# A change to a kernel

A Trainium2 kernel in Tile for eight cores. Each change is traced through the code before it is run; then its result is given, and at the end why.

## The inputs

From the reference program:

~~~python
kernel_name = 'mk_flamingo_gated_d1_seqx_r2_54b98f'
~~~

The reference program's inputs, by name, type and shape, before any split over the cores:

~~~text
x: bfloat16 [32, 256, 512]
ctx_1024: bfloat16 [32, 256, 512]
g_xattn: bfloat16 [1]
g_ffn: bfloat16 [1]
L0_xattn_Wq: bfloat16 [512, 512]
L0_xattn_bq: bfloat16 [512]
L0_xattn_Wk: bfloat16 [512, 512]
L0_xattn_bk: bfloat16 [512]
L0_xattn_Wv: bfloat16 [512, 512]
L0_xattn_bv: bfloat16 [512]
L0_xattn_Wo: bfloat16 [512, 512]
L0_xattn_bo: bfloat16 [512]
L0_ffn_clip_x: bfloat16 [1]
L0_ffn_clip_down: bfloat16 [1]
L0_ffn_w_gate: bfloat16 [1408, 512]
L0_ffn_w_up: bfloat16 [1408, 512]
L0_ffn_w_down: bfloat16 [512, 1408]
~~~

## The kernel

This version passes the check below. Lines that stand in the diff are not repeated here, as marked.

~~~python
from contextlib import ExitStack
import ml_dtypes
import numpy as np
import concourse.bass as bass
from concourse import mybir
from concourse.replica_groups import get_dma_mask_from_physical, logical_to_physical_core_id
F32 = mybir.dt.float32
BF16 = mybir.dt.bfloat16
AF = mybir.ActivationFunctionType
ALU = mybir.AluOpType
AX = mybir.AxisListType
ENG = mybir.EngineType
MAGIC = 12582912.0
GROUPS = [list(range(8))]
ALL = ("core_a", "core_b", "hbm")
WG, WU, WL, WD, SC, SDB, BLOB = 0, 512, 1024, 1408, 2112, 2120, 2248
def input_shard_spec():
    return {
        "x": (ALL, None, None),
        "ctx_1024": (ALL, None, None),
        "L0_ffn_w_gate": (ALL, None),
        "L0_ffn_w_up": (ALL, None),
        "L0_ffn_w_down": (ALL, None),
    }
def _const_table():
    t = np.zeros((128, 128 + 128 + 6), np.float32)
    t[:, :128] = np.eye(128)
    for q in range(96):
        for r in range(8):
            t[q, 128 + r * 16 + q % 16] = 1.0
        t[q, 256 + q // 16] = 1.0
    return t
def kernel(tc, ins, outs):
    nc = tc.nc
    out = outs[0][:, :, :]
    ins = {k: a[tuple(slice(None) for _ in a.shape)] for k, a in ins.items()}
    es = ExitStack()
# ... lines 38 to 100 stand in the diff
    gsrc = cst.tile([128, 4], BF16, name="gsrc")
    for k, n in enumerate(("g_xattn", "g_ffn", "L0_ffn_clip_x", "L0_ffn_clip_down")):
        nc.gpsimd.dma_start(gsrc[:, k : k + 1], ins[n].unsqueeze(0).broadcast_to([128, 1]))
    wg_sb = p1.tile([128, 512], BF16, name="wg_sb")
# ... lines 105 to 194 stand in the diff
        b, et = units[u]
        q0 = b * 256
        s = ps_s.tile([128, 2, 2, 256], F32, name="s")
        for kt in range(2):
            for j in range(2):
                r = 32 * (2 * jp + j)
                nc.tensor.matmul(
                    s[:, j, kt, :],
                    kT[r : r + 32, et, q0 + kt * 128 : q0 + kt * 128 + 128],
                    qT[r : r + 32, et, q0 : q0 + 256],
                    start=True, stop=True, tile_position=(r, 0),
                )
        pt = pp.tile([128, 2, 2, 256], BF16, name="pt", bufs=4)
        nc.scalar.activation(pt[:], s[:], AF.Exp, scale=SCALE)
        pts[u, jp] = pt
# ... lines 210 to 216 stand in the diff
                for j in range(4):
                    h = et * 4 + j
                    lhs = v[:, 2 * b + kt, h * 32 : h * 32 + 32] if part == 0 else ones_b[:]
                    nc.tensor.matmul(
                        o[32 * j : 32 * j + 32, part, :], lhs, pts[u, j // 2][:, j % 2, kt, :],
                        start=kt == 0, stop=kt == 1, tile_position=(0, 32 * j),
                    )
        return o
    def normalise(u, o):
        b, et = units[u]
        rl = pp.tile([128, 256], F32, name="rl", bufs=2)
        rr = pp.tile([128, 256], F32, name="rr", bufs=2)
        nc.scalar.activation(rl[:], o[:, 1, :], AF.Ln)
# ... lines 230 to 236 stand in the diff
        for et in range(4):
            nc.tensor.matmul(
                ps[:], oT[:, et, (t % 2) * 128 : (t % 2) * 128 + 128], wT["Wo"][:, et, :], start=et == 0, stop=et == 3
            )
        nc.vector.scalar_tensor_tensor(x2[:, t, :], ps[:], tgx, x2[:, t, :], ALU.mult, ALU.add)
    def ln2(b):
        mv, rs = layernorm_stats(x2[:, 2 * b : 2 * b + 2], 2, "2")
        y = raw.tile([128, 2, 512], F32, name="y", tag="raw")
        ys[b] = y
        for k, t in enumerate((2 * b, 2 * b + 1)):
            nc.vector.tensor_scalar(y[:, k, :], x2[:, t, :], mv[:, k, 0:1], rs[:, k : k + 1], ALU.subtract, ALU.mult)
            nc.vector.tensor_reduce(ymx[:, t : t + 1], y[:, k, :], AX.X, ALU.max, apply_absolute_value=True)
    units = [(b, et) for et in range(4) for b in range(2)] + [(b, et) for b in (2, 3) for et in range(4)]
    done = set()
    fills = []
    def run(name):
        while name not in done:
            n, f = fills.pop(0)
            f()
            done.add(n)
    def some(k):
        for _ in range(k):
            if fills:
# ... lines 260 to 311 stand in the diff
        nc.vector.tensor_reduce(mine[:], pt[:], AX.X, ALU.max)
        with tc.collective(replica_groups=GROUPS, shared_outs=[got[:]], sems=1) as cc:
            inc = cc.remote_dma_broadcast_einops(got[:], mine[:], remote_sem=cc.sems[0], repeat="R p f -> S p (R f)")
# ... lines 315 to 368 stand in the diff
    nc.vector.tensor_scalar(sh[:], pb[:], cld, None, ALU.mult)
# ... lines 370 to 390 stand in the diff
    nsem = 8
    with tc.collective(replica_groups=GROUPS, shared_outs=[recv[:]], sems=nsem) as cc:
        for arm in tc.SwitchCoreId([ENG.Pool, ENG.SP], n=128):
            rank = arm.logical % 8
            base = arm.logical - rank
            node = arm.node_id_4
            def phys(r):
                return logical_to_physical_core_id(base + r, node)
            if rank == 0:
                cc.wait_entry_barrier(synchronizes=[recv[:]])
                inc = sum(bin(get_dma_mask_from_physical(phys(r), int(arm))).count("1") for r in range(1, 8))
                for t in range(8):
                    cc.wait_inc(cc.sems[t], inc, acquire=[recv[:, t]])
                    nc.sync.dma_start(ov[t, :, 0, :], obuf[:, t, :])
                    nc.sync.dma_start(ov[t, :, 1:8, :], recv[:, t])
            else:
                me = int(arm)
                dst = phys(0)
                for t in range(8):
                    cc.remote_dma(
# ... lines 411 to 455 stand in the diff
        nc.vector.tensor_copy(blob[:, SDB : SDB + 128].bitcast(F32), pd[:])
        with tc.collective(replica_groups=GROUPS, shared_outs=[every[:]], sems=1) as cc:
            inc = cc.remote_dma_broadcast_einops(every[:], blob[:], remote_sem=cc.sems[0], repeat="R p f -> S p R f")
            cc.wait_inc(cc.sems[0], inc, acquire=[every[:]])
        for g in range(2):
            for c in range(3):
                o = WL + g * 48 + c * 16
                for ht in range(4):
                    nc.gpsimd.tensor_copy(
# ... lines 465 to 470 stand in the diff
        nc.vector.tensor_tensor(
            lm[:], jmask[0:96, :].rearrange("p (r j) -> p r j", r=8), es_f[0:96, :, 2:3].broadcast_to([96, 8, 16]), ALU.mult
        )
# ... lines 474 to 480 stand in the diff
~~~

## The check

Each version is built for the chip and then run in the instruction-level simulator with its race detector on. The run must end, and the outputs must be finite and agree with the reference within bounds. A version can fail by a data race, a semaphore race, a deadlock, NaN or inf, wrong values, a read of memory that it has not written, or a refusal by the build. The simulator fills memory that was never written with NaN and refuses most reads of bytes that still belong to an earlier tile. Tile gives a tile its slot at its first write; tiles of one tag take their slots in the order in which the code first writes them, while other ready work may be reordered; a deadlock over slots is found when the kernel is built.

## Change 1, to the kernel above

~~~diff
--- before.py
+++ after.py
@@ -38,63 +38,67 @@
     with es:
         _body(tc, nc, ins, out, es)
 def _body(tc, nc, ins, out, es):
-    es.enter_context(tc.manual_schedule(engines={ENG.PE, ENG.Activation}))
+    es.enter_context(tc.manual_schedule(engines={ENG.PE, ENG.Activation, ENG.DVE}))
     x_d = ins["x"].rearrange("b s d -> (b s) d")
     c_d = ins["ctx_1024"].rearrange("b s d -> (b s) d")
     es.enter_context(nc.allow_non_contiguous_dma("small bias loads"))
     es.enter_context(nc.allow_low_precision("bf16 matmul operands"))
     cst = es.enter_context(tc.tile_pool(name="cst", bufs=1))
-    nc.scalar.preload_act_table_set("natural_log_exp_and_others")
+    small = es.enter_context(tc.tile_pool(name="small", bufs=2))
+    wk = es.enter_context(tc.tile_pool(name="wk", bufs=2))
+    ps_mm = es.enter_context(tc.tile_pool(name="ps_mm", bufs=2, space=bass.MemoryType.PSUM))
+    ps_s = es.enter_context(tc.tile_pool(name="ps_s", bufs=2, space=bass.MemoryType.PSUM))
+    ps_o = es.enter_context(tc.tile_pool(name="ps_o", bufs=2, space=bass.MemoryType.PSUM))
     ident_b = cst.tile([128, 128], BF16, name="ident_b")
     tab = cst.tile([128, 262], F32, name="tab")
     ident_d = nc.inline_tensor(np.eye(128, dtype=ml_dtypes.bfloat16), name="ident_d")
     tab_d = nc.inline_tensor(_const_table(), name="tab_d")
-    nc.gpsimd.dma_start(ident_b[:], ident_d[:, :])
     ident_f = tab[:, 0:128]
     jmask = tab[:, 128:256]
     gmask = tab[:, 256:262]
     ones_b = cst.tile([128, 32], BF16, name="ones_b")
-    nc.vector.memset(ones_b[:], 1.0)
     ones_row = cst.tile([1, 128], F32, name="ones_row")
-    nc.vector.memset(ones_row[:], 1.0)
     eps_c = cst.tile([128, 1], F32, name="eps_c")
-    nc.vector.memset(eps_c[:], 1e-5)
     magic_c = cst.tile([128, 1], F32, name="magic_c")
-    nc.vector.memset(magic_c[:], MAGIC)
     every = cst.tile([128, 8, BLOB], BF16, name="every")
     wleft = cst.tile([128, 2, 3, 4, 128], BF16, name="wleft")
     x2 = cst.tile([128, 8, 512], F32, name="x2")
     sgs = cst.tile([128, 2, 11], F32, name="sgs")
     gates = cst.tile([128, 4], F32, name="gates")
-    small = es.enter_context(tc.tile_pool(name="small", bufs=2))
+    hbuf = cst.tile([128, 11, 1024], BF16, name="hbuf")
+    hmx = cst.tile([128, 22], F32, name="hmx")
+    ymx = cst.tile([128, 8], F32, name="ymx")
+    qT = cst.tile([128, 4, 1024], BF16, name="qT")
     ph1 = ExitStack()
     p1 = ph1.enter_context(tc.tile_pool(name="p1", bufs=1))
     ld = ph1.enter_context(tc.tile_pool(name="ld", bufs=2))
-    pp = ph1.enter_context(tc.tile_pool(name="pp", bufs=3))
-    ps_mm = ph1.enter_context(tc.tile_pool(name="ps_mm", bufs=2, space=bass.MemoryType.PSUM))
-    ps_s = ph1.enter_context(tc.tile_pool(name="ps_s", bufs=2, space=bass.MemoryType.PSUM))
-    ps_o = ph1.enter_context(tc.tile_pool(name="ps_o", bufs=2, space=bass.MemoryType.PSUM))
+    pp = ph1.enter_context(tc.tile_pool(name="pp", bufs=2))
     raw = ph1.enter_context(tc.tile_pool(name="raw", bufs=4))
     def raw_tile(name):
         return raw.tile([128, 4, 512], BF16, name=name, tag="raw")
     xv = x_d.rearrange("(t p) d -> p t d", p=128)
     x_h = [raw_tile("x0"), raw_tile("x1")]
-    cT = [p1.tile([128, 4, 512], BF16, name=f"cT{h}") for h in range(2)]
+    cT = p1.tile([128, 4, 1024], BF16, name="cT")
+    xT = p1.tile([128, 4, 1024], BF16, name="xT")
     wT = {n: p1.tile([128, 4, 512], BF16, name=f"T_{n}") for n in ("Wk", "Wq", "Wv", "Wo")}
-    def load_w(n):
-        nc.sync.dma_start_transpose(wT[n][:], ins["L0_xattn_" + n])
+    def load_w(n, r0, r1):
+        nc.sync.dma_start_transpose(wT[n][:, :, r0:r1], ins["L0_xattn_" + n][r0:r1, :])
+    def load_c(r0, r1):
+        nc.sync.dma_start_transpose(cT[:, :, r0:r1], c_d[r0:r1, :])
     nc.scalar.dma_start(x_h[0][:, 0:2], xv[:, 0:2])
     nc.scalar.dma_start(x_h[0][:, 2:4], xv[:, 2:4])
-    load_w("Wk")
-    nc.sync.dma_start_transpose(cT[0][:], c_d[0:512, :])
-    load_w("Wq")
-    load_w("Wv")
-    nc.sync.dma_start_transpose(cT[1][:], c_d[512:1024, :])
-    load_w("Wo")
+    nc.gpsimd.dma_start(ident_b[:], ident_d[:, :])
     bias = {}
-    for n in ("bq", "bk"):
+    for n in ("bk", "bq"):
         bias[n] = cst.tile([128, 4], BF16, name=f"sb_{n}")
         nc.gpsimd.dma_start(bias[n][:], ins["L0_xattn_" + n].rearrange("(t p) -> p t", p=128))
+    load_w("Wk", 0, 128)
+    load_c(0, 256)
+    load_w("Wq", 0, 128)
+    load_c(256, 512)
+    load_w("Wv", 0, 512)
+    load_w("Wk", 128, 512)
+    load_w("Wq", 128, 512)
     for n in ("bv", "bo"):
         bias[n] = cst.tile([128, 512], BF16, name=f"sb_{n}")
         nc.gpsimd.dma_start(bias[n][:], ins["L0_xattn_" + n].unsqueeze(0).broadcast_to([128, 512]))
@@ -105,90 +109,94 @@
     wu_sb = p1.tile([128, 512], BF16, name="wu_sb")
     wl_sb = p1.tile([96, 512], BF16, name="wl_sb")
     wd_sb = p1.tile([64, 1408], BF16, name="wd_sb")
-    nc.scalar.dma_start(x_h[1][:], xv[:, 4:8])
+    nc.sync.dma_start(x_h[1][:], xv[:, 4:8])
+    load_c(512, 1024)
     nc.sync.dma_start(wg_sb[:], ins["L0_ffn_w_gate"][0:128, :])
     nc.sync.dma_start(wu_sb[:], ins["L0_ffn_w_up"][0:128, :])
     nc.sync.dma_start(wl_sb[0:48, :], ins["L0_ffn_w_gate"][128:176, :])
     nc.sync.dma_start(wl_sb[48:96, :], ins["L0_ffn_w_up"][128:176, :])
     nc.sync.dma_start(wd_sb[:], ins["L0_ffn_w_down"][:, :])
+    load_w("Wo", 0, 512)
     nc.sync.dma_start(tab[:], tab_d[:, :])
-    gf = small.tile([128, 4], F32, name="gf")
-    nc.scalar.activation(gf[:, 0:2], gsrc[:, 0:2], AF.Exp, scale=2.0)
-    nc.scalar.activation(gf[:, 2:4], gsrc[:, 2:4], AF.Exp, scale=-1.0)
-    nc.vector.tensor_scalar(gf[:], gf[:], 1.0, None, ALU.add)
-    gr = small.tile([128, 4], F32, name="gr")
-    nc.vector.reciprocal(gr[:], gf[:])
-    nc.vector.tensor_scalar(gates[:, 0:2], gr[:, 0:2], -2.0, 1.0, ALU.mult, ALU.add)
-    nc.vector.tensor_scalar(gates[:, 2:4], gr[:, 2:4], 1.0 / 127.0, None, ALU.mult)
+    nc.scalar.preload_act_table_set("natural_log_exp_and_others")
+    nc.vector.memset(eps_c[:], 1e-5)
+    nc.vector.memset(ones_b[:], 1.0)
+    nc.vector.memset(ones_row[:], 1.0)
+    nc.vector.memset(magic_c[:], MAGIC)
+    tgbo = p1.tile([128, 512], F32, name="tgbo")
     tgx, tgf, clx, cld = (gates[:, k : k + 1] for k in range(4))
+    def make_gates():
+        gf = small.tile([128, 4], F32, name="gf")
+        nc.scalar.activation(gf[:, 0:2], gsrc[:, 0:2], AF.Exp, scale=2.0)
+        nc.scalar.activation(gf[:, 2:4], gsrc[:, 2:4], AF.Exp, scale=-1.0)
+        nc.vector.tensor_scalar(gf[:], gf[:], 1.0, None, ALU.add)
+        gr = small.tile([128, 4], F32, name="gr")
+        nc.vector.reciprocal(gr[:], gf[:])
+        nc.vector.tensor_scalar(gates[:, 0:2], gr[:, 0:2], -2.0, 1.0, ALU.mult, ALU.add)
+        nc.vector.tensor_scalar(gates[:, 2:4], gr[:, 2:4], 1.0 / 127.0, None, ALU.mult)
+        nc.gpsimd.tensor_scalar(tgbo[:], bias["bo"][:], tgx, None, ALU.mult)
+        for t in range(8):
+            nc.gpsimd.tensor_tensor(x2[:, t, :], x_h[t // 4][:, t % 4, :], tgbo[:], ALU.add)
     def layernorm_stats(src, nt, tag):
         st = small.tile([128, nt, 6], F32, name="st" + tag)
         mv = small.tile([128, nt, 2], F32, name="mv" + tag)
         for t in range(nt):
             nc.vector.bn_stats(st[:, t, :], src[:, t, :])
+        for t in range(nt):
             nc.vector.bn_aggr(mv[:, t, :], st[:, t, :])
         lnv = small.tile([128, nt], F32, name="lnv" + tag)
         rs = small.tile([128, nt], F32, name="rs" + tag)
         nc.scalar.activation(lnv[:], mv[:, :, 1], AF.Ln, bias=eps_c[:])
         nc.scalar.activation(rs[:], lnv[:], AF.Exp, scale=-0.5)
         return mv, rs
-    trp = ph1.enter_context(tc.tile_pool(name="trp", bufs=2))
-    xT = [None, None]
-    qT = cst.tile([128, 4, 1024], BF16, name="qT")
     kT = p1.tile([128, 4, 1024], BF16, name="kT")
     v = p1.tile([128, 8, 512], BF16, name="v")
-    def transpose_rows(src, dst, ntile, eng):
-        for d2 in range(2):
-            ps = ps_mm.tile([128, 2, 128 * ntile], BF16, name="tp", tag="mm")
-            for k in range(2):
-                for t in range(ntile):
-                    nc.tensor.transpose(
-                        ps[:, k, 128 * t : 128 * t + 128],
-                        src[:, t, (2 * d2 + k) * 128 : (2 * d2 + k) * 128 + 128],
-                        ident_b[:],
-                    )
-            dv = dst[:, 2 * d2 : 2 * d2 + 2, :]
-            if eng == "v":
-                nc.vector.tensor_copy(dv, ps[:])
-            else:
-                nc.scalar.copy(dv, ps[:])
-    def proj_T(wt, src, dst, b, half, et, eng):
-        tok0 = 512 * half
-        ps = ps_mm.tile([128, 512], F32, name="pj", tag="mm")
+    def evac(eng, dst, ps):
+        if eng == "v":
+            nc.vector.tensor_copy(dst, ps)
+        else:
+            nc.scalar.copy(dst, ps)
+    xns = {}
+    def ln1(b):
+        src = x_h[b // 2][:, 2 * (b % 2) : 2 * (b % 2) + 2]
+        mv, rs = layernorm_stats(src, 2, "1")
+        xn = ld.tile([128, 2, 512], BF16, name="xn")
+        for t in range(2):
+            nc.vector.tensor_scalar(
+                xn[:, t, :], src[:, t, :], mv[:, t, 0:1], rs[:, t : t + 1], ALU.subtract, ALU.mult
+            )
+        xns[b] = xn
+    def xtr(b, eng):
+        ps = ps_mm.tile([128, 4, 256], BF16, name="tp", tag="mm")
+        for dt in range(4):
+            for t in range(2):
+                nc.tensor.transpose(
+                    ps[:, dt, 128 * t : 128 * t + 128], xns[b][:, t, dt * 128 : dt * 128 + 128], ident_b[:]
+                )
+        evac(eng, xT[:, :, b * 256 : b * 256 + 256], ps[:])
+    def proj(n, src, dst, b, et, tok0, ntok, eng):
+        ps = ps_mm.tile([128, ntok], F32, name="pj", tag="mm")
         for dt in range(4):
             nc.tensor.matmul(
-                ps[:], wt[:, dt, et * 128 : et * 128 + 128], src[:, dt, :], start=dt == 0, stop=dt == 3,
+                ps[:], wT[n][:, dt, et * 128 : et * 128 + 128], src[:, dt, tok0 : tok0 + ntok],
+                start=dt == 0, stop=dt == 3,
             )
+        dv = dst[:, et, tok0 : tok0 + ntok]
         if eng == "v":
-            nc.vector.tensor_scalar(dst[:, et, tok0 : tok0 + 512], ps[:], b[:, et : et + 1], None, ALU.add)
+            nc.vector.tensor_scalar(dv, ps[:], b[:, et : et + 1], None, ALU.add)
         else:
-            nc.scalar.activation(dst[:, et, tok0 : tok0 + 512], ps[:], AF.Identity, bias=b[:, et : et + 1])
-    def proj_k(half, et, eng="v"):
-        proj_T(wT["Wk"], cT[half], kT, bias["bk"], half, et, eng)
-    def proj_q(half, et, eng="v"):
-        proj_T(wT["Wq"], xT[half], qT, bias["bq"], half, et, eng)
+            nc.scalar.activation(dv, ps[:], AF.Identity, bias=b[:, et : et + 1])
+    def proj_k(et, tok0, ntok=512, eng="v"):
+        proj("Wk", cT, kT, bias["bk"], et, tok0, ntok, eng)
+    def proj_q(et, tok0, ntok=512, eng="v"):
+        proj("Wq", xT, qT, bias["bq"], et, tok0, ntok, eng)
     def proj_v(t):
         ps = ps_mm.tile([128, 512], F32, name="pv", tag="mm")
         for dt in range(4):
             nc.tensor.matmul(
-                ps[:], cT[t // 4][:, dt, (t % 4) * 128 : (t % 4) * 128 + 128], wT["Wv"][:, dt, :],
-                start=dt == 0, stop=dt == 3,
+                ps[:], cT[:, dt, t * 128 : t * 128 + 128], wT["Wv"][:, dt, :], start=dt == 0, stop=dt == 3,
             )
         nc.vector.tensor_tensor(v[:, t, :], ps[:], bias["bv"][:], ALU.add)
-    def ln1(half, eng):
-        t0 = 4 * half
-        mv, rs = layernorm_stats(x_h[half], 4, "1")
-        xn = ld.tile([128, 4, 512], BF16, name="xn")
-        for t in range(4):
-            nc.vector.tensor_scalar(
-                xn[:, t, :], x_h[half][:, t, :], mv[:, t, 0:1], rs[:, t : t + 1], ALU.subtract, ALU.mult
-            )
-        xT[half] = trp.tile([128, 4, 512], BF16, name="xT", tag="T")
-        return lambda: transpose_rows(xn[:, 0:4], xT[half], 4, eng)
-    tgbo = p1.tile([128, 512], F32, name="tgbo")
-    nc.vector.tensor_scalar(tgbo[:], bias["bo"][:], tgx, None, ALU.mult)
-    for t in range(8):
-        nc.gpsimd.tensor_tensor(x2[:, t, :], x_h[t // 4][:, t % 4, :], tgbo[:], ALU.add)
     SCALE = 1.0 / float(np.sqrt(32.0))
     pts, oTs = {}, {}
     def scores(u, jp):
@@ -210,7 +218,7 @@
     def weighted(u):
         b, et = units[u]
         if et == 0:
-            oTs[b] = pp.tile([128, 4, 256], BF16, name="oT", bufs=3)
+            oTs[b] = pp.tile([128, 4, 256], BF16, name="oT", bufs=2)
         o = ps_o.tile([128, 2, 256], F32, name="o")
         for part in range(2):
             for kt in range(2):
@@ -230,7 +238,6 @@
         nc.scalar.activation(rr[:], rl[:], AF.Exp, scale=-1.0)
         nc.vector.tensor_tensor(oTs[b][:, et, :], o[:, 0, :], rr[:], ALU.mult)
     ys = [None] * 4
-    ymx = cst.tile([128, 8], F32, name="ymx")
     def wo(t):
         ps = ps_mm.tile([128, 512], F32, name="po", tag="mm")
         oT = oTs[t // 2]
@@ -260,52 +267,68 @@
                 run(fills[0][0])
     def add(name, f, *a):
         fills.append((name, lambda: f(*a)))
-    add("x0", ln1(0, "s"))
-    add("k00", proj_k, 0, 0, "s")
-    add("q00", proj_q, 0, 0, "v")
+    ln1(0)
+    xtr(0, "s")
+    proj_k(0, 0, 256, "s")
+    proj_q(0, 0, 256, "v")
+    ln1(1)
+    scores(0, 0)
+    scores(0, 1)
+    xtr(1, "v")
+    proj_k(0, 256, 256)
+    proj_q(0, 256, 256)
+    make_gates()
+    fw, scales = ffn_weights(tc, nc, ps_mm, p1, small, wk, every, wleft, sgs, wg_sb, wu_sb, wl_sb, wd_sb,
+                     ident_f, jmask, gmask)
     for t in range(4):
         add(f"v{t}", proj_v, t)
     for et in range(1, 4):
-        add(f"k0{et}", proj_k, 0, et)
-        add(f"q0{et}", proj_q, 0, et)
-    run("q00")
-    add("x1", ln1(1, "v"))
+        add(f"k0{et}", proj_k, et, 0)
+        add(f"q0{et}", proj_q, et, 0)
+        if et < 3:
+            add(f"ln1{et}", ln1, et + 1)
+            add(f"xtr{et}", xtr, et + 1, "v")
     for et in range(4):
-        add(f"k1{et}", proj_k, 1, et)
-        add(f"q1{et}", proj_q, 1, et)
+        add(f"k1{et}", proj_k, et, 512)
+        add(f"q1{et}", proj_q, et, 512)
         if et == 0:
             for t in range(4, 8):
                 add(f"v{t}", proj_v, t)
-    fw = ffn_weights(tc, nc, ps_mm, p1, small, cst, every, wleft, sgs, wg_sb, wu_sb, wl_sb, wd_sb,
-                     ident_b, ident_f, jmask, gmask)
-    for k, f in enumerate(fw):
-        add(f"fw{k}", f)
-    scores(0, 0)
-    scores(0, 1)
     nu = len(units)
     for i in range(nu):
         b, et = units[i]
-        nfill = 2 if i < 8 else 1
+        nfill = 2 if i < 10 else 1
+        if i >= 2 and units[i - 2][1] == 3:
+            bb = units[i - 2][0]
+            for t in (2 * bb, 2 * bb + 1):
+                fills.insert(t % 2, (f"wo{t}", lambda t=t: wo(t)))
+            fills.insert(2, (f"ln{bb}", lambda bb=bb: ln2(bb)))
         some(nfill)
         if i + 1 < nu:
             b1, e1 = units[i + 1]
-            run(f"q{b1 // 2}{e1}")
+            if i:
+                run(f"q{b1 // 2}{e1}" if e1 or b1 > 1 else "v1")
             scores(i + 1, 0)
             some(nfill - 1)
             scores(i + 1, 1)
         run(f"v{2 * b + 1}")
+        if i >= 4 and fw:
+            fw.pop(0)()
         o = weighted(i)
         normalise(i, o)
-        if et == 3:
-            for t in (2 * b, 2 * b + 1):
-                fills.insert(t % 2, (f"wo{t}", lambda t=t: wo(t)))
-            fills.insert(2, (f"ln{b}", lambda b=b: ln2(b)))
+    while fw:
+        fw.pop(0)()
     while fills:
         some(1)
-    def allreduce_max(cols, ps_pool, tag):
+    wo(6)
+    wo(7)
+    ln2(3)
+    nc.scalar.preload_act_table_set("silu_and_others")
+    scales()
+    def allreduce_max(cols, tag):
         m = small.tile([128, 1], F32, name="m" + tag)
         nc.vector.tensor_reduce(m[:], cols, AX.X, ALU.max)
-        pt = ps_pool.tile([1, 128], F32, name="mt" + tag, tag="mm")
+        pt = ps_mm.tile([1, 128], F32, name="mt" + tag, tag="mm")
         nc.tensor.transpose(pt[:], m[:], ident_f)
         mine = cst.tile([1, 1], F32, name="mine" + tag)
         got = cst.tile([1, 8], F32, name="got" + tag)
@@ -315,54 +338,68 @@
             cc.wait_inc(cc.sems[0], inc, acquire=[got[:]])
         g = small.tile([1, 1], F32, name="g" + tag)
         nc.vector.tensor_reduce(g[:], got[:], AX.X, ALU.max)
-        pb = ps_pool.tile([128, 1], F32, name="pb" + tag, tag="mm")
+        pb = ps_mm.tile([128, 1], F32, name="pb" + tag, tag="mm")
         nc.tensor.matmul(pb[:], ones_row[:], g[:], start=True, stop=True)
         return pb
-    pb = allreduce_max(ymx[:], ps_mm, "x")
+    pb = allreduce_max(ymx[:], "x")
     sx = cst.tile([128, 1], F32, name="sx")
     ix = cst.tile([128, 1], F32, name="ix")
     nc.vector.tensor_scalar(sx[:], pb[:], clx, None, ALU.mult)
     nc.vector.reciprocal(ix[:], sx[:])
     nc.vector.tensor_scalar(sgs[:], sgs[:], sx[:], None, ALU.mult)
-    xqT = [qT[:, :, 0:512], qT[:, :, 512:1024]]
-    nc.scalar.preload_act_table_set("silu_and_others")
-    for half in range(2):
-        xq = ld.tile([128, 4, 512], BF16, name="xq", tag="xn")
-        for k in range(4):
-            t = 4 * half + k
-            ta = pp.tile([128, 512], F32, name="ta", bufs=2)
-            tb = pp.tile([128, 512], BF16, name="tb", bufs=2)
+    xqT = qT
+    xq_ps = {}
+    def quant_x(t):
+        ta = wk.tile([128, 512], F32, name="ta", tag="f", bufs=3)
+        xq = wk.tile([128, 512], BF16, name="xq")
+        if t % 2 == 0:
             nc.scalar.activation(ta[:], ys[t // 2][:, t % 2, :], AF.Identity, bias=magic_c[:], scale=ix[:])
-            nc.vector.tensor_scalar(tb[:], ta[:], MAGIC, 127.0, ALU.subtract, ALU.min)
-            nc.vector.tensor_scalar(xq[:, k, :], tb[:], -128.0, None, ALU.max)
-        transpose_rows(xq[:, 0:4], xqT[half], 4, "v")
+        else:
+            nc.gpsimd.tensor_scalar(ta[:], ys[t // 2][:, t % 2, :], ix[:], MAGIC, ALU.mult, ALU.add)
+        nc.vector.tensor_scalar(xq[:], ta[:], MAGIC, 127.0, ALU.subtract, ALU.min)
+        nc.vector.tensor_scalar(xq[:], xq[:], -128.0, None, ALU.max)
+        ps = ps_mm.tile([128, 4, 128], BF16, name="xqp", tag="mm")
+        for ht in range(4):
+            nc.tensor.transpose(ps[:, ht, :], xq[:, ht * 128 : ht * 128 + 128], ident_b[:])
+        xq_ps[t] = ps
+    def quant_x_evac(t):
+        evac("v" if t % 2 == 0 else "s", xqT[:, :, t * 128 : t * 128 + 128], xq_ps[t][:])
+    def gate_up(nt, c):
+        ps = ps_s.tile([128, 2, 512], F32, name="s")
+        for g in range(2):
+            for ht in range(4):
+                if c < 8:
+                    lhs = every[:, c, g * 512 + ht * 128 : g * 512 + ht * 128 + 128]
+                else:
+                    lhs = wleft[:, g, c - 8, ht, :]
+                nc.tensor.matmul(
+                    ps[:, g, :], lhs, xqT[:, ht, nt * 512 : nt * 512 + 512], start=ht == 0, stop=ht == 3
+                )
+        sil = wk.tile([128, 512], F32, name="sil", tag="f", bufs=3)
+        nc.scalar.activation(sil[:], ps[:, 0, :], AF.Silu, scale=sgs[:, 0, c : c + 1])
+        hv = hbuf[:, c, nt * 512 : nt * 512 + 512]
+        nc.vector.scalar_tensor_tensor(hv, ps[:, 1, :], sgs[:, 1, c : c + 1], sil[:], ALU.mult, ALU.mult)
+        k = nt * 11 + c
+        nc.vector.tensor_reduce(hmx[:, k : k + 1], hv, AX.X, ALU.max, apply_absolute_value=True)
+    for t in range(4):
+        quant_x(t)
+        if t:
+            quant_x_evac(t - 1)
+    quant_x_evac(3)
+    for c in range(11):
+        gate_up(0, c)
+        if c in (1, 3, 5, 7):
+            quant_x(4 + c // 2)
+        if c in (2, 4, 6, 8):
+            quant_x_evac(3 + c // 2)
+    for c in range(11):
+        gate_up(1, c)
     ph1.close()
-    ph2 = ExitStack()
-    p2 = ph2.enter_context(tc.tile_pool(name="p2", bufs=1))
-    sp = ph2.enter_context(tc.tile_pool(name="sp", bufs=3))
-    hbuf = p2.tile([128, 11, 1024], BF16, name="hbuf")
-    hmx = p2.tile([128, 22], F32, name="hmx")
-    ps_f = ph2.enter_context(tc.tile_pool(name="ps_f", bufs=3, space=bass.MemoryType.PSUM))
-    ps_d = ph2.enter_context(tc.tile_pool(name="ps_d", bufs=2, space=bass.MemoryType.PSUM))
-    for nt in range(2):
-        for c in range(11):
-            ps = []
-            for g in range(2):
-                p = ps_f.tile([128, 512], F32, name=f"gu{g}")
-                for ht in range(4):
-                    if c < 8:
-                        lhs = every[:, c, g * 512 + ht * 128 : g * 512 + ht * 128 + 128]
-                    else:
-                        lhs = wleft[:, g, c - 8, ht, :]
-                    nc.tensor.matmul(p[:], lhs, xqT[nt][:, ht, :], start=ht == 0, stop=ht == 3)
-                ps.append(p)
-            sil = sp.tile([128, 512], F32, name="sil")
-            nc.scalar.activation(sil[:], ps[0][:], AF.Silu, scale=sgs[:, 0, c : c + 1])
-            hv = hbuf[:, c, nt * 512 : nt * 512 + 512]
-            nc.vector.scalar_tensor_tensor(hv, ps[1][:], sgs[:, 1, c : c + 1], sil[:], ALU.mult, ALU.mult)
-            k = nt * 11 + c
-            nc.vector.tensor_reduce(hmx[:, k : k + 1], hv, AX.X, ALU.max, apply_absolute_value=True)
-    pb = allreduce_max(hmx[:], ps_d, "h")
+    p2 = es.enter_context(tc.tile_pool(name="p2", bufs=1))
+    sp = es.enter_context(tc.tile_pool(name="sp", bufs=2))
+    recv = p2.tile([128, 8, 7, 512], BF16, name="recv")
+    obuf = p2.tile([128, 8, 512], BF16, name="obuf")
+    pb = allreduce_max(hmx[:], "h")
     sh = cst.tile([128, 1], F32, name="sh")
     ih = cst.tile([128, 1], F32, name="ih")
     fs = cst.tile([128, 1], F32, name="fs")
@@ -370,21 +407,28 @@
     nc.vector.reciprocal(ih[:], sh[:])
     nc.vector.tensor_scalar(fs[:], sh[:], tgf, None, ALU.mult)
     sdb = every[:, :, SDB : SDB + 128].bitcast(F32)
-    obuf = p2.tile([128, 8, 512], BF16, name="obuf")
-    recv = p2.tile([128, 8, 7, 512], BF16, name="recv")
+    hqs = {}
+    def quant_h(t):
+        ha = sp.tile([128, 11, 128], F32, name="ha")
+        hb = sp.tile([128, 11, 128], BF16, name="hb")
+        hq = sp.tile([128, 11, 128], BF16, name="hq")
+        for c0, c1 in ((0, 4), (4, 11)) if t == 0 else ((0, 11),):
+            nc.scalar.activation(
+                ha[:, c0:c1], hbuf[:, c0:c1, t * 128 : t * 128 + 128], AF.Identity, bias=magic_c[:], scale=ih[:]
+            )
+            nc.vector.tensor_scalar(hb[:, c0:c1], ha[:, c0:c1], MAGIC, 127.0, ALU.subtract, ALU.min)
+            nc.vector.tensor_scalar(hq[:, c0:c1], hb[:, c0:c1], -128.0, None, ALU.max)
+        hqs[t] = hq
+    quant_h(0)
     for t in range(8):
-        ha = sp.tile([128, 11, 128], F32, name="ha", bufs=2)
-        hb = sp.tile([128, 11, 128], BF16, name="hb", bufs=2)
-        hq = sp.tile([128, 11, 128], BF16, name="hq", bufs=2)
-        nc.scalar.activation(ha[:], hbuf[:, :, t * 128 : t * 128 + 128], AF.Identity, bias=magic_c[:], scale=ih[:])
-        nc.vector.tensor_scalar(hb[:], ha[:], MAGIC, 127.0, ALU.subtract, ALU.min)
-        nc.vector.tensor_scalar(hq[:], hb[:], -128.0, None, ALU.max)
-        ps = ps_d.tile([128, 8, 64], F32, name="dn", tag="mm")
+        if t + 1 < 8:
+            quant_h(t + 1)
+        ps = ps_o.tile([128, 8, 64], F32, name="o")
         for c in range(11):
             nc.tensor.matmul(
-                ps[:], hq[:, c, :], every[:, :, WD + c * 64 : WD + c * 64 + 64], start=c == 0, stop=c == 10
+                ps[:], hqs[t][:, c, :], every[:, :, WD + c * 64 : WD + c * 64 + 64], start=c == 0, stop=c == 10
             )
-        tt = sp.tile([128, 8, 64], F32, name="tt", bufs=2)
+        tt = sp.tile([128, 8, 64], F32, name="tt")
         nc.vector.scalar_tensor_tensor(tt[:], ps[:], fs[:], sdb, ALU.mult, ALU.mult)
         nc.vector.tensor_tensor(obuf[:, t, :], tt[:].rearrange("p a b -> p (a b)"), x2[:, t, :], ALU.add)
     ov = out.rearrange("b s d -> (b s) d").rearrange("(r t p) d -> t p r d", t=8, p=128)
@@ -411,45 +455,49 @@
                         recv[:, t, rank - 1, :], obuf[:, t, :], remote_sem=cc.sems[t],
                         pid=dst % 8, routing_id=arm.pa.rid, dma_engine_mask=get_dma_mask_from_physical(me, dst),
                     )
-    ph2.close()
-def ffn_weights(tc, nc, ps_mm, p1, small, cst, every, wleft, sgs, wg_sb, wu_sb, wl_sb, wd_sb,
-                ident_b, ident_f, jmask, gmask):
+def ffn_weights(tc, nc, ps_mm, p1, small, wk, every, wleft, sgs, wg_sb, wu_sb, wl_sb, wd_sb,
+                ident_f, jmask, gmask):
     blob = p1.tile([128, BLOB], BF16, name="blob")
     nc.gpsimd.memset(blob[:, SC : SC + 8], 0.0)
     nc.gpsimd.memset(blob[:, WL:WD], 0.0)
     sc = blob[:, SC : SC + 8].bitcast(F32)
     sd = small.tile([64, 1], F32, name="sd")
-    def part(k, src, n, w):
+    invs = {}
+    def prep(k, src, n, w):
         mx = small.tile([n, 1], F32, name=f"wmx{k}")
         nc.vector.tensor_reduce(mx[:], src[:], AX.X, ALU.max, apply_absolute_value=True)
         s = sc[0:n, k : k + 1] if k < 3 else sd[:]
         nc.vector.tensor_scalar(s, mx[:], 1.0 / 127.0, None, ALU.mult)
         inv = small.tile([n, 1], F32, name=f"winv{k}")
         nc.vector.reciprocal(inv[:], s)
-        wr = p1.tile([n, w], F32, name=f"wr{k}", tag="wr")
         wq = p1.tile([n, w], BF16, name=f"wq{k}", tag="wq")
-        nc.gpsimd.tensor_scalar(wr[:], src[:], inv[:], MAGIC, ALU.mult, ALU.add)
+        wrs = []
+        for q in range(2):
+            wr = wk.tile([n, w // 2], F32, name=f"wr{k}", tag="wr")
+            nc.gpsimd.tensor_scalar(wr[:], src[:, q * (w // 2) : (q + 1) * (w // 2)], inv[:], MAGIC, ALU.mult, ALU.add)
+            wrs.append(wr)
+        invs[k] = (wq, wrs)
+    def finish(k, src, n, w):
+        wq, wrs = invs[k]
+        for q in range(2):
+            wr = wrs[q]
+            if k < 3:
+                nc.vector.tensor_scalar(wq[:, q * 256 : q * 256 + 256], wr[:], MAGIC, None, ALU.subtract)
+            else:
+                wr3 = wr[:].rearrange("p (r i) -> p r i", r=4)
+                nc.vector.tensor_scalar(
+                    wq[:, q * 512 : q * 512 + 512].rearrange("p (r i) -> p r i", r=4),
+                    wr3[:, :, 0:128], MAGIC, None, ALU.subtract,
+                )
+                nc.vector.tensor_scalar(
+                    wq[:, 1024:1408].rearrange("p (c r i) -> p r c i", c=3, r=8)[:, 4 * q : 4 * q + 4],
+                    wr3[:, :, 128:176].rearrange("p r (c i) -> p r c i", c=3), MAGIC, None, ALU.subtract,
+                )
         if k < 3:
-            nc.vector.tensor_scalar(wq[:], wr[:], MAGIC, None, ALU.subtract)
-            ps = ps_mm.tile([128, 4, n], BF16, name="wtp", tag="mm")
-            for ht in range(4):
-                nc.tensor.transpose(ps[:, ht, :], wq[:, ht * 128 : ht * 128 + 128], ident_b[0:n, 0:n])
             o = (WG, WU, WL)[k]
-            nc.vector.tensor_copy(blob[:, o : o + 4 * n].rearrange("p (h i) -> p h i", h=4), ps[:])
+            nc.sync.dma_start_transpose(blob[:, o : o + 4 * n].rearrange("p (h i) -> p h i", h=4), wq[:])
         else:
-            wr3 = wr[:].rearrange("p (r i) -> p r i", r=8)
-            nc.vector.tensor_scalar(
-                wq[:, 0:1024].rearrange("p (r i) -> p r i", r=8), wr3[:, :, 0:128], MAGIC, None, ALU.subtract
-            )
-            for c in range(3):
-                nc.vector.tensor_scalar(
-                    wq[:, 1024 + c * 128 : 1152 + c * 128].rearrange("p (r i) -> p r i", r=8),
-                    wr3[:, :, 128 + 16 * c : 144 + 16 * c], MAGIC, None, ALU.subtract,
-                )
-            ps = ps_mm.tile([128, 11, 64], BF16, name="wdp", tag="mm")
-            for c in range(11):
-                nc.tensor.transpose(ps[:, c, :], wq[:, c * 128 : c * 128 + 128], ident_b[0:64, 0:64])
-            nc.vector.tensor_copy(blob[:, WD : WD + 704], ps[:].rearrange("p c o -> p (c o)"))
+            nc.sync.dma_start_transpose(blob[:, WD : WD + 704].rearrange("p (c o) -> p c o", c=11), wq[:])
     def gather():
         pd = ps_mm.tile([128, 64], F32, name="pd", tag="mm")
         nc.tensor.matmul(pd[:], sd[:].broadcast_to([64, 128]), ident_f[0:64, 0:64], start=True, stop=True)
@@ -465,6 +513,7 @@
                         wleft[:, g, c, ht, :].rearrange("p (r i) -> p r i", r=8),
                         every[:, :, o + ht * 96 : o + ht * 96 + 16],
                     )
+    def scales():
         es_f = every[:, :, SC : SC + 8].bitcast(F32)
         nc.vector.tensor_copy(sgs[:, :, 0:8], es_f[:, :, 0:2].rearrange("p r g -> p g r"))
         lm = small.tile([96, 8, 16], F32, name="lm")
@@ -474,7 +523,9 @@
         pl = ps_mm.tile([128, 6], F32, name="pl", tag="mm")
         nc.tensor.matmul(pl[:], lm[:].rearrange("p r j -> p (r j)"), gmask[0:96, :], start=True, stop=True)
         nc.vector.tensor_copy(sgs[:, :, 8:11], pl[:].rearrange("p (g c) -> p g c", g=2))
+    ws = ((0, wg_sb, 128, 512), (1, wu_sb, 128, 512), (2, wl_sb, 96, 512), (3, wd_sb, 64, 1408))
     thunks = []
-    for k, (src, n, w) in enumerate(((wg_sb, 128, 512), (wu_sb, 128, 512), (wl_sb, 96, 512), (wd_sb, 64, 1408))):
-        thunks.append(lambda k=k, src=src, n=n, w=w: part(k, src, n, w))
-    return [*thunks, gather]
+    for w in ws:
+        thunks.append(lambda w=w: prep(*w))
+        thunks.append(lambda w=w: finish(*w))
+    return [*thunks, gather], scales
~~~

### Trace

1. The diff, hunk by hunk.
 - Head: DVE joins PE and Activation in `manual_schedule`. `small`, `wk` and three PSUM pools open for the whole body. `hbuf`, `hmx`, `ymx`, `qT` go to `cst`. `cT`, `xT` become single tiles, and the transposing loads are split by rows.
 - Second hunk: `x_h[1]` moves to the sync queue. `make_gates`, `ln1`, `xtr`, `proj` work per 256 rows; `bn_aggr` gets its own loop.
 - Attention: `oT` bufs 3 to 2. `wo`/`ln2` fills are inserted two units later, and weight thunks run from unit 4.
 - FFN: `quant_x`/`quant_x_evac` are split, and `gate_up` uses `ps_s` tag `s`. The down product uses `ps_o` tag `o`, with `quant_h` one tile ahead.
 - `ffn_weights`: `prep`/`finish` with half-width `wr`, DMA transposes instead of PE transposes, and `scales` split from `gather`.

2. PSUM banks. `ps_mm` has 2 slots of one bank. `s` as `[128, 2, 2, 256]` F32 is 4096 B, 2 slots, 4 banks. `o` is 2048 B, 2 slots, 2 banks. The total is 8 of 8. New users: `tp` `[128, 4, 256]` BF16 is 2048 B; `gate_up`'s `[128, 2, 512]` F32 is 4096 B, one bank per `g`; the down tile `[128, 8, 64]` F32 is 2048 B. No second PSUM pool opens later, so all 8 banks suffice.

3. SBUF while `ph1` is open, bytes per partition padded to 32.
 - `cst`: 256 + 1056 + 64 + 512 + 32 + 32 + 35968 (`every`) + 6144 (`wleft`) + 16384 (`x2`) + 96 + 32 + 22528 (`hbuf`) + 96 + 32 + 8192 (`qT`) + 64 + 2048 + 32 + 128 + 160 = 93856.
 - `small`: 1312 per buffer, 2624. `wk`: 2·2816 + 3·2048 + 2·1024 = 13824.
 - `p1`: 8192 + 8192 + 16384 + 3072 + 2816 + 2048 + 16384 + 4512 + 2816 = 64416.
 - `ld` 4096, `pp` 8192 + 4096 + 4096 = 16384, `raw` 16384.
 - Sum 211584. The Trainium skill's SBUF page gives about 208 KiB usable, so about 1,200 remain. Tight, but it fits. After `ph1.close()`: 110304 + 57344 + 8192 + 26624 = 202464, smaller.

4. First reads at the start. `ln1(0)` reads `x_h[0][:, 0:2]`, loaded on the scalar queue; `eps_c` is set before in DVE order. `proj_k(0, 0, 256)` reads `wT["Wk"]` columns 0:128 and `cT` 0:256, exactly `load_w("Wk", 0, 128)` and `load_c(0, 256)`. `proj_q(0, 0, 256)` reads `xT` 0:256 from `xtr(0)`. `scores(0, *)` reads `kT`/`qT` block 0, columns 0:256, all written. `scores(1, *)` needs 256:512, written by the second pair. `make_gates` writes `gates` before `tgbo` reads `tgx`, then the `x2` adds follow.

5. Does any `run` look for a missing fill, or use one too early? Trip i=0: fills `v0`, `v1`, `v2`, no `q` run, `run("v1")` already done. Trip 1 runs `q01`, then `v3`. `xtr(2)` and `xtr(3)` sit after `q01` and `q02` in the list, before `k10`/`q10`, so `q10` finds `xT` 512:1024. Trip 7 runs `q10` for unit 8, with `k10` before it. `v5` and `v7` are in the list. The names `ln11`, `ln12` do not collide with `ln0`, `ln1`, `ln2`.

6. Can two `oT` slots lock the in-order engines? `oT` 0 and 1 take them at units 0 and 1. Unit 8 first writes `oT` 2 in `normalise(8)`. At i=8, `units[6]` is (0, 3), so `wo0`, `wo1` go to the front and `some(2)` issues both before `weighted(8)`. For `oT` 3 at i=12, `wo2`, `wo3` are inserted at i=9, where `nfill` is still 2. `wo4`/`wo5` come at i=13, and `wo(6)`, `wo(7)`, `ln2(3)` after the drain. Each release precedes its taker on PE and DVE.

7. Other slots. `pt` has 4: unit i+1's two are written while unit i's two live, and `weighted(i)` frees them before unit i+2. `raw` holds x0, x1, y0, y1; y2 waits for x0's readers (`ln1`, the `x2` adds), all earlier in the code. `xn` 2 waits for `xtr(0)`.

8. `xqp` crosses calls on two `mm` slots: quant 0, 1, evac 0, quant 2, evac 1, quant 3, evac 2, evac 3. At most two are live. In `gate_up`, quant 4 at c=1 and evac 4 at c=2, up to quant 7 at c=7 and evac 7 at c=8; none overlap. Tag `f` has three slots for `ta` and `sil`; each is freed by the DVE operation right after its writer. The Pool branch for odd `t` reads and writes only SBUF, legal there. `xq` in place: ta minus MAGIC, min 127, then max −128 on integers that BF16 holds; the overlap is exact, not shifted.

9. `qT` doubles as `xqT`. Evac 4 writes columns 512:640 while `gate_up(0, c)` reads 0:512; all scores come earlier in PE order, and the tile's dependencies order the overwrite.

10. Weights. `prep(k)` writes two `wr` halves on Pool and `finish(k)` frees them before `prep(k+1)`. Single-slot `wq` is written first in `finish`, so the next write waits for the previous DMA. For k=3, w/2 = 704 = 4·176; each half fills 512 columns, plus `[64, 4, 3, 16]` on both sides. Target columns 1024 + c·128 + r·16 + i equal the old layout.

11. Are the new DMA transposes legal? Source rows 128, 128, 96, 64 are multiples of 16, dtype is BF16, the queue is SP, the destination is SBUF. Offsets 0, 1024, 2048, 2816 B divide by 32, matching the Trainium skill's DMA page. Output `[p, h, i]` = `wq[i, h·128 + p]`, the form the weight loads use. The blob broadcast reads the whole `blob`, so it waits for the core's own transposes. The same page warns of remote writes beside transposes: a peer's broadcast could arrive while this core still transposes. The printed lines show no explicit order for arrivals; it is a chip hazard of timing, and nothing printed makes it a certain failure here.

12. `gather` and `scales`. Nine thunks from i=4 end at i=12, so `every` arrives before `scales()`. `sgs` is filled before the multiply by `sx`. The silu set loads after the last Ln/Exp of `ln2(3)`.

13. Tail. `quant_h(t+1)` takes the other `hq` slot, last read by the matmuls of tile t−1. `recv` overlays closed `ph1` memory.

14. Weighing. No certain fault was found. The tightest spots are the roughly 1,200 spare bytes and the two `oT` slots, the latter closed by the `some(nfill)` that issues `wo0`/`wo1` at i=8. The riskiest new access is the SBUF-to-SBUF transpose into `blob`, closed for data order by the broadcast reading `blob[:]`. The forecast is a pass, with residual doubt over space and those transposes.

Verdict before the run: it passes the check (chance of passing: 80 in 100).

### Result

The version passed the check.

## Why change 1 passed

A near version deadlocked:

~~~text
concourse.bass_interp.DeadlockException: Deadlock detected!
Tile oT_816 (needed by I-838, InstTensorTensor from kernel.py::239) is waiting for a slot of tag 'oT' (without tag= or offset=, a tile's tag is its name) of pool 'pp' (bufs=2); all of that tag's slots are held by oT_330, oT_398.
Tile o_914 (needed by I-915, InstMatmult from kernel.py::228) is waiting for a slot of tag 'o' (without tag= or offset=, a tile's tag is its name) of pool 'ps_o' (bufs=2); all of that tag's slots are held by o_817, o_862.
If the tiles on a line above must be live at the same time, raise bufs= for their tag or give some of them another tag.
[cut]
~~~

From that version to this one:

~~~diff
--- before.py
+++ after.py
@@ -298,5 +298,10 @@
     for i in range(nu):
         b, et = units[i]
-        nfill = 2 if i < 8 else 1
+        nfill = 2 if i < 10 else 1
+        if i >= 2 and units[i - 2][1] == 3:
+            bb = units[i - 2][0]
+            for t in (2 * bb, 2 * bb + 1):
+                fills.insert(t % 2, (f"wo{t}", lambda t=t: wo(t)))
+            fills.insert(2, (f"ln{bb}", lambda bb=bb: ln2(bb)))
         some(nfill)
         if i + 1 < nu:
@@ -312,9 +317,4 @@
         o = weighted(i)
         normalise(i, o)
-        if i >= 2 and units[i - 2][1] == 3:
-            bb = units[i - 2][0]
-            for t in (2 * bb, 2 * bb + 1):
-                fills.insert(t % 2, (f"wo{t}", lambda t=t: wo(t)))
-            fills.insert(2, (f"ln{bb}", lambda bb=bb: ln2(bb)))
     while fw:
         fw.pop(0)()
~~~

The likeliest break was the two `oT` slots with PE and DVE in program order. `normalise(8)` first writes the third `oT`, so every reader of the first, `wo0` and `wo1`, must be issued before PE can stall.

At i=8 the insertion now stands before `some(nfill)`, and `nfill = 2 if i < 10 else 1` issues both ahead of `weighted(8)`. At i=9 `wo2` and `wo3` go out likewise.

In the near version the insertion followed `normalise(i)`, and `nfill` was 1 from i=8. Counting the fills, only `wo0` went out at i=9. The end of trip 9 then inserted `wo2`, `wo3` and `ln1` at the front, ahead of the waiting `wo1`. Trip 10 issued `wo2` and reached `weighted(10)`.

That is the message: I-838 waits for an `oT` slot held by oT_330 and oT_398. I-915 waits for an `o` slot held by o_817 and o_862, whose DVE readers are I-838 and, likely, the next unit's multiply behind it. `wo1` stood behind I-915 on PE.

The deciding rule, slots freed only after the tile's last use while manual engines keep code order, fits the code and message.

The trace in hindsight. Step 6 decided it: `some(2)` at i=8 issues `wo0` and `wo1` before `weighted(8)`, and `nfill` 2 at i=9 covers `wo2` and `wo3`; both recount correctly. It did not name the front insertion that lets later `wo` fills overtake `wo1`, which the near run exposed. Step 1 has two slips, neither of which bears on the result: only `hbuf` and `hmx` go to `cst`, since the removed lines already allot `ymx` and `qT` there, and not all the helpers work per 256 rows, since `make_gates` covers all eight row tiles and `proj_k` and `proj_q` default to `ntok=512`. Step 3's 211584 bytes recount exactly, with about 1,200 spare.

The result settles the doubt over space and the build's acceptance of the transposes into `blob`. Step 11's doubt, a peer's remote writes arriving while this core transposes, stays open for the chip: the Trainium skill's hang page names such a hazard, and a simulator pass cannot close it.

To carry over. When a pool's `bufs` is cut under in-order engines, list the issue position of every reader of the oldest tile against the first write that needs its slot, including later insertions at the front of a fill queue that can overtake a pending reader.
